# A change to a kernel

A Trainium2 kernel in raw Bass. Each change is traced through the code before it is run; then its result is given, and at the end why.

## The inputs

The reference program's inputs, by name, type and shape:

~~~text
x: float32 [4, 256, 256]
cond_2048: float32 [4, 256]
L0_cond_W_emb: float32 [256, 512]
L0_cond_b_emb: float32 [512]
L0_cond_g_norm: float32 [256]
L0_cond_W_qkv: float32 [256, 768]
L0_cond_g_q: float32 [16]
L0_cond_g_k: float32 [16]
L0_cond_W_out: float32 [256, 256]
L0_attn_W_qkv: float32 [256, 768]
L0_attn_W_out: float32 [256, 256]
L0_attn_b_out: float32 [256]
L0_ffn_w_gate: float32 [256, 1024]
L0_ffn_w_up: float32 [256, 1024]
L0_ffn_w_down: float32 [1024, 256]
L1_cond_W_ih: float32 [256, 768]
L1_cond_W_hh: float32 [256, 768]
L1_cond_b_ih: float32 [768]
L1_cond_b_hh: float32 [768]
L1_attn_w_qkv: float32 [256, 768]
L1_attn_w_o: float32 [256, 256]
L1_cond2_rms_weight: float32 [256]
L1_cond2_Wk: float32 [256, 256]
L1_cond2_Wo: float32 [256, 256]
L1_cond2_ln_gamma: float32 [256]
L1_cond2_ln_beta: float32 [256]
L1_ffn_Wr: float32 [256, 1]
L1_ffn_br: float32 [1]
L1_ffn_W1: float32 [256, 1024]
L1_ffn_b1: float32 [1024]
L1_ffn_W2: float32 [1024, 256]
L1_ffn_b2: float32 [256]
~~~

## The kernel

This version passes the check below. Parts that the changes do not touch are left out, as marked.

~~~python
from contextlib import ExitStack
import numpy as np
import concourse.bass as bass
from concourse import mybir
ALU = mybir.AluOpType
ACT = mybir.ActivationFunctionType
AX = mybir.AxisListType
F32 = mybir.dt.float32
BF16 = mybir.dt.bfloat16
I32 = mybir.dt.int32
P = 128
B, S, D = 4, 256, 256
NH, HD = 16, 16
# ... lines 14 to 19 left out
HC = NH * 32 // P
# ... lines 21 to 32 left out
def shape_constants():
# ... lines 34 to 43 left out
    inv = (np.float32(1.0) / np.float32(10000.0) ** (np.arange(0, HD, 2, dtype=np.float32) / np.float32(HD))).astype(np.float32)
    for t in range(ST):
        ang = ((t * P + p).astype(np.float32)[:, None] * inv[None, :]).astype(np.float32)
# ... lines 47 to 52 left out
def build(nc, d, out):
    ctx = ExitStack()
    with ctx:
        def sb(name, shape, dt=F32):
            return ctx.enter_context(nc.sbuf_tensor(name, shape, dt))
        def psum(name, shape=(P, 512), dt=F32):
            return ctx.enter_context(nc.psum_tensor(name, list(shape), dt))
        def sem(name):
            return ctx.enter_context(nc.semaphore(name))
# ... lines 62 to 68 left out
        shared = sb("shared", [P, 4 * HC * S])
        w_kt = shared[:, 0:KC * FF].rearrange("p (c n) -> p c n", c=KC)
        w_down = shared[:, KC * FF:].rearrange("p (c n) -> p c n", c=FC)
# ... lines 72 to 96 left out
        grids = sb("grids", [P, 4 * B * S])
        grid, x0, wt0, wt1 = (grids[:, B * S * n:B * S * (n + 1)].rearrange("p (b s) -> p b s", b=B) for n in range(4))
        work = sb("work", [P, 6144])
        npair = work[:, 4096:5248]
        g_row = [a.rearrange("p (u g n) -> p u g n", u=32, g=2) for a in (big_flat[:, 0:4096], grids[:, :])]
        def part(at, *shape):
# ... lines 103 to 105 left out
            return work[:, at:at + n].rearrange(f"p ({lhs}) -> p {lhs}", **dict(zip(names, shape)))
# ... lines 107 to 115 left out
        qT = sb("qT", [P, HC, S])
# ... lines 117 to 121 left out
        prob = [work[:, 3072 + 512 * k:3584 + 512 * k] for k in range(4)] + [probs_b[:, k, :] for k in range(4)]
        oq = part(5120, NH // 4, S)
        rinv = sb("rinv", [P, ST, NH])
        o_sb = sb("o_sb", [P, ST, D])
        sums = sb("sums", [P, NT])
        rstd = sb("rstd", [P, NT])
        adaA = sb("adaA", [P, KC, B])
        adaB = sb("adaB", [P, KC, B])
        banks8 = psum("banks8", (P, 8 * 512))
        bank = [banks8[:, 512 * k:512 * (k + 1)] for k in range(8)]
        pS, pT, pO, pM = bank[0:2], bank[2:4], bank[4], bank[5:8]
        ident = cst[:, C_ID:C_ID + P]
        amax = sb("amax", [P, B * ST, 3])
        amax3 = sb("amax3", [P, 3])
        gmax = sb("gmax", [P, 3])
        scl = sb("scl", [P, 3])
        inv = sb("inv", [P, 3])
        sscale = sb("sscale", [P, 1])
        ident16 = sb("ident16", [P, P], BF16)
        as16 = lambda a: a.bitcast(BF16)
# ... lines 142 to 149 stand in the diff
        kTs = [shared[:, 1024 * n:1024 * (n + 1)].rearrange("p (g s) -> p g s", g=HC) for n in range(2)]
        qTs = [qT, shared[:, 2048:3072].rearrange("p (g s) -> p g s", g=HC)]
        qRs = [shared[:, 3072 + S * n:3072 + S * (n + 1)] for n in range(2)]
        quads = [work[:, 3072:5120], probs_b[:, :, :].rearrange("p a b -> p (a b)")]
        quad_s = banks8[:, 0:2048]
        pR, pX, pY = pM
        big_end = big_flat[:, 5120:6144]
        c_qkp = [qkp, shared[:, 0:KC * FF].rearrange("p (t h e) -> p t h e", t=ST, e=32)]
        c_vs = [v_sb, big_end.rearrange("p (t h e) -> p t h e", t=ST, e=VW)]
        c_kT = [grids[:, 1024 * n:1024 * (n + 1)].rearrange("p (g s) -> p g s", g=HC) for n in range(2)]
        c_qT = [qT, grids[:, 2048:3072].rearrange("p (g s) -> p g s", g=HC)]
        c_qR = [grids[:, 3072 + S * n:3072 + S * (n + 1)] for n in range(2)]
        c_p = [work[:, 1536 * n:1536 * (n + 1)].rearrange("p (j x) -> p j x", j=4) for n in range(2)]
        raw = part(3072, ST, 2 * D)
        turned = part(4096, ST, 2 * D)
        quad_c = quad_s.rearrange("p (j x) -> p j x", j=4)
        zero8 = sb("zero8", [P, ST, 4])
# ... lines 167 to 171 left out
        hid, sgm, kept = (work[:, FF * n:FF * (n + 1)] for n in range(3))
# ... lines 173 to 183 left out
        pre_n = sb("pre_n", [P, 16])
        nzh = sb("nzh", [P, 24])
        ld_x = sem("ld_x")
        ld_c = sem("ld_c")
        ld_w1 = sem("ld_w1")
        ld_g = sem("ld_g")
        rd_pe, rd_act, rd_dve, rd_pool = sem("rd_pe"), sem("rd_act"), sem("rd_dve"), sem("rd_pool")
        dve_step, act_step, pool_step = sem("dve_step"), sem("act_step"), sem("pool_step")
        zero_ok = sem("zero_ok")
        s_sums, s_rstd, s_xr, s_ada, s_adat = sem("s_sums"), sem("s_rstd"), sem("s_xr"), sem("s_ada"), sem("s_adat")
        s_xt, s_xtc = sem("s_xt"), sem("s_xtc")
        s_ms = sem("s_ms")
        (a_s, a_max, a_r, a_re, a_k, a_exp, a_v, a_oqc, a_ot, a_on, a_otc, a_qkv, a_qkvc, a_sq, a_ms, a_qkn, a_t, a_t0c, a_tq1c, a_tk1c,
         a_q2, a_q2x, a_q2c, a_w, a_wotc, a_wpc, a_root, a_rq) = (sem("a_" + n) for n in (
            "s max r re k exp v oqc ot on otc qkv qkvc sq ms qkn t t0c tq1c tk1c q2 q2x q2c w wotc wpc root rq").split())
        (c_s, c_m, c_r, c_re, c_k, c_e, c_v, c_oqc, c_ot, c_on, c_otc, c_pj, c_x, c_qkv, c_qc, c_vc, c_rot, c_t, c_tc, c_td) = (sem("c_" + n) for n in (
            "s m r re k e v oqc ot on otc pj x qkv qc vc rot t tc td").split())
# ... lines 201 to 208 stand in the diff
        ld_hh, ld_w3, ld_f, g_zero, g_zero5 = sem("ld_hh"), sem("ld_w3"), sem("ld_f"), sem("g_zero"), sem("g_zero5")
        g_h, g_hist, g_rm, g_nm, g_zm, g_tr, g_tn, g_tz, g_sr, g_sz, g_th, g_pn, g_zh, g_gi, g_ni, g_gd, g_nd, g_act, g_g2, g_sdr, g_sdn, g_sdz, g_open, g_row0 = (sem("g_" + n) for n in (
            "h hist rm nm zm tr tn tz sr sz th pn zh gi ni gd nd act g2 sdr sdn sdz open row0").split())
        (f_wtc, f_ks, f_x3, f_x3b, f_kr, f_aexp, f_yT, f_rs8, f_lnn, f_fxc, f_wexp, f_gelu, f_pe, f_dve) = (sem("f_" + n) for n in (
            "wtc ks x3 x3b kr aexp yT rs8 lnn fxc wexp gelu pe dve").split())
        in_order = (("wt", 2), ("keys", 1), ("x3", 4), ("srow", 1), ("attb", 1), ("proj", 1), ("y", 4), ("dot", 1), ("lb", 1), ("wrow", 1), ("fx", 1), ("selT", 1),
                    ("h1", 2), ("twc", 1), ("ol", 1), ("sc", 4))
        before = {n: sum(c for _, c in in_order[:k]) for k, (n, _) in enumerate(in_order)}
        def from_pe(name, n):
            return before[name] + n
        of_dve = (("kms", 1), ("score", 1), ("sh", 1), ("att", 1), ("attd", 1), ("projc", 1), ("yd", 4), ("var", 1), ("nm", 1), ("dg", 1), ("sel", 1), ("wsh", 1), ("tw", 1),
                  ("selTc", 1), ("xw", 1), ("out", 4))
        dve_before = {n: sum(c for _, c in of_dve[:k]) for k, (n, _) in enumerate(of_dve)}
        def from_dve(name, n):
            return dve_before[name] + n
        brT = sb("brT", [P, KC, B * NBLK])
        rowv = sb("rowv", [P, 7, D])
# ... lines 226 to 241 left out
        selT = work[:, 2048:2048 + S]
        kscr, xw = (work[:, 4096 + D * n:4096 + D * (n + 1)] for n in (1, 2))
# ... lines 244 to 261 left out
        def keep_warm(n, bank):
            for _ in range(n):
                nc.tensor.matmul(bank[:, :], zero16[:, 0:P], zero16[:, :], start=True, stop=True, skip_group_check=True)
# ... lines 265 to 273 left out
        def phase1_pe(pe):
# ... lines 275 to 279 left out
            def v_in(b):
                for t in range(ST):
                    for k in range(KC):
                        mm = nc.tensor.matmul(pR[:, t * D:(t + 1) * D], xnT[:, k, b * S + t * P:b * S + (t + 1) * P], w_qkv1[:, k, 2 * D:3 * D],
                                              start=(k == 0), stop=(k == KC - 1), skip_group_check=True)
                mm.then_inc(a_qkv, 1)
            def heads_in(b, side, half):
                pe.wait_ge(a_qkn, 2 * b + 2)
                if half == 0:
# ... lines 289 to 292 left out
                    if b >= 2:
                        pe.wait_ge((a_q2x, a_q2c)[side], (b - 1, 2 * b - 3)[side])
                elif b == 0 and side == 0:
                    pe.wait_ge(a_qkvc, 3)
                out = pR if half else (pX, pY)[side]
                for c in range(2):
                    for t in range(ST):
                        h0 = side * NH + 4 * (2 * half + c)
# ... lines 301 to 303 left out
            def scores(b, g):
# ... lines 305 to 314 left out
                for t in range(ST):
                    for j in range(4):
                        r = slice(32 * j, 32 * j + 32)
                        mm = nc.tensor.matmul(bank[j][:, t * S:(t + 1) * S], qTs[b % 2][r, g, t * P:(t + 1) * P], kTs[b % 2][r, g, :],
                                              start=True, stop=True, skip_group_check=True)
                mm.then_inc(a_s, 1)
            def rows_again(b, g):
# ... lines 322 to 334 left out
                for t in range(ST):
                    mm = nc.tensor.transpose(pR[:, t * P:(t + 1) * P], qkps[b % 2][:, t, 4 * g:4 * g + 4, :].rearrange("p h e -> p (h e)"), ident)
                mm.then_inc(a_r, 1)
            def by_key(b, g):
                G = 4 * b + g
                pe.wait_ge(a_re, G + 1)
                for t in range(ST):
                    for j in range(4):
                        r = slice(32 * j, 32 * j + 32)
                        mm = nc.tensor.matmul(bank[j][:, t * S:(t + 1) * S], kTs[b % 2][r, g, t * P:(t + 1) * P], qRs[G % 2][r, :],
                                              start=True, stop=True, skip_group_check=True)
                mm.then_inc(a_k, 1)
# ... lines 347 to 367 left out
            def out_cols(b):
                pe.wait_ge(a_on, b + 1)
                for c in range(KC):
                    for t in range(ST):
                        mm = nc.tensor.transpose(pR[:, c * S + t * P:c * S + (t + 1) * P], o_sb[:, t, c * P:(c + 1) * P], ident)
# ... lines 373 to 381 left out
            def second_v(b):
                for t in range(ST):
                    for k in range(KC):
                        mm = nc.tensor.matmul(pR[:, t * D:(t + 1) * D], oT[:, k, t * P:(t + 1) * P], w_qkv2[:, k, 2 * D:3 * D],
                                              start=(k == 0), stop=(k == KC - 1), skip_group_check=True)
                mm.then_inc(a_q2, 1)
            def fused_weights(m):
# ... lines 389 to 391 left out
                if m == 1:
                    for n in range(KC):
                        for k in range(KC):
                            mm = nc.tensor.matmul(pR[:, n * D:(n + 1) * D], oT[:, k, n * P:(n + 1) * P], w_qkv2[:, k, 2 * D:3 * D],
# ... lines 396 to 400 left out
            for k in range(KC):
                for m in range(KC):
                    mm = nc.tensor.transpose(bank[3][:, k * D + m * P:k * D + (m + 1) * P], w_out1[:, m, k * P:(k + 1) * P], ident)
            mm.then_inc(a_w, 1)
            keep_warm(6, bank[0])
            for side in range(2):
                heads_in(0, side, 0)
            for b in range(B):
# ... lines 409 to 454 left out
                if b + 1 < B:
                    for side in range(2):
                        heads_in(b + 1, side, 0)
# ... lines 458 to 471 left out
        def phase1_act(act):
            def qk_out(b, t):
# ... lines 474 to 476 left out
                nc.scalar.copy(tmp[:, t, :], (pX, pY)[t][:, :]).then_inc(a_qkvc, 1)
            def v_out(b):
                act.wait_ge(a_qkv, 3 * b + 3)
                nc.scalar.copy(vs[b % 2][:, :, :, 0:HD], pR[:, :].rearrange("p (t h e) -> p t h e", t=ST, e=HD)).then_inc(a_qkvc, 1)
            def out_of_groups(b, n):
                act.wait_ge(a_v, 4 * b + 2 * n + 2)
                nc.scalar.copy(oq[:, 2 * n:2 * n + 2, :].rearrange("p g s -> p (g s)"), pO[:, :]).then_inc(a_oqc, 1)
            def out_cols_out(b):
                act.wait_ge(a_ot, 3 * b + 3)
                nc.scalar.copy(oT[:, :, :].rearrange("p a b -> p (a b)"), pR[:, :]).then_inc(a_otc, 1)
            def second_out(b):
                act.wait_ge(a_q2, 3 * b + 2)
                nc.scalar.copy(big[:, ST * b + 1, 0:2 * D], pY[:, :]).then_inc(a_q2c, 1)
            def second_v_out(b):
                act.wait_ge(a_q2, 3 * b + 3)
                nc.scalar.copy(big[:, ST * b:ST * b + ST, 2 * D:3 * D], pR[:, :].rearrange("p (a b) -> p a b", a=ST)).then_inc(a_q2c, 1)
# ... lines 493 to 503 left out
            nc.scalar.copy(oT[:, :, :].rearrange("p a b -> p (a b)"), bank[3][:, :]).then_inc(a_wotc, 1)
            for b in range(B):
                for g in range(4):
                    if g == 0:
                        act.wait_ge(a_t, 4 * b + 3)
                        nc.scalar.activation(qTs[b % 2][:, 2:4, :].rearrange("p a b -> p (a b)"), pR[:, :], ACT.Identity, scale=g_col[:, 0:1]).then_inc(a_tq1c, 1)
# ... lines 510 to 524 left out
                    act.wait_ge(a_k, 4 * b + g + 1)
# ... lines 526 to 533 left out
        def phase1_pool(pool):
# ... lines 535 to 549 left out
                for dst, idx, w in ((gmats[b], x0, wt0), (gm1, ix1, wt1)):
                    for k in range(KC):
                        a = nc.gpsimd.tensor_scalar(dst[:, k, :], idx[:, b, :], cst[:, C_PART + k:C_PART + k + 1], None, ALU.is_equal)
                    ch.done(a)
                    for k in range(KC):
                        a = nc.gpsimd.tensor_tensor(dst[:, k, :], dst[:, k, :], w[:, b, :], ALU.mult)
                    ch.done(a)
                nc.gpsimd.tensor_tensor(gmats[b], gmats[b], gm1, ALU.add).then_inc(e_gm, 1)
                pool.wait_ge(e_gm, b + 1)
            pool.wait_ge(a_qkvc, 2)
            pool.wait_ge(a_rq, 1)
            rows_of(0, 1)
            pool.wait_ge(e_grid, 1)
            for b in range(B):
                resampling(b)
                if b + 1 < B:
                    normalised(b + 1)
            pool.wait_ge(a_qkn, 2 * B)
# ... lines 568 to 580 stand in the diff
            chain = Chain(v, dve_step, n0)
            def mean_squares(b, tiles):
                for t in tiles:
                    v.wait_ge(a_sq, 2 * b + t + 1)
                    a = nc.vector.tensor_reduce(ssq[:, t, :], sq[:, t, :].rearrange("p (h e) -> p h e", e=HD), AX.X, ALU.add)
                    chain.done(a)
                if ST - 1 in tiles:
                    nc.vector.tensor_scalar(nrm[:, :, :], ssq[:, :, :], 1.0 / HD, 1e-6, ALU.mult, ALU.add).then_inc(a_ms, 1)
            def heads_out(b):
                v.wait_ge(a_t, 4 * b + 1)
                nc.vector.tensor_scalar(qTs[b % 2][:, 0:2, :].rearrange("p a b -> p (a b)"), pX[:, :], g_col[:, 0:1], None, ALU.mult).then_inc(a_t0c, 1)
                v.wait_ge(a_t, 4 * b + 2)
                nc.vector.tensor_copy(kTs[b % 2][:, 0:2, :].rearrange("p a b -> p (a b)"), pY[:, :]).then_inc(a_t0c, 1)
            def late_keys(b):
                v.wait_ge(a_t, 4 * b + 4)
                nc.vector.tensor_copy(kTs[b % 2][:, 2:4, :].rearrange("p a b -> p (a b)"), pR[:, :]).then_inc(a_tk1c, 1)
            def out_normalised(b):
                v.wait_ge(a_ot, 3 * b + 2)
# ... lines 599 to 628 left out
            heads_out(0)
            for b in range(B):
                for g in range(4):
# ... lines 632 to 635 left out
                    if G == 3:
# ... lines 637 to 639 left out
                        nc.vector.tensor_tensor(w_qkv2[:, :, 2 * D:3 * D], w_qkv2[:, :, 2 * D:3 * D], pR[:, :].rearrange("p (m n) -> p m n", m=KC), ALU.add).then_inc(a_wpc, 1)
                    v.wait_ge(a_r, G + 1)
                    nc.vector.tensor_scalar(qRs[G % 2], pR[:, 0:S], g_col[:, 0:1], None, ALU.mult).then_inc(a_re, 1)
                    if g == 0:
                        late_keys(b)
# ... lines 645 to 656 left out
                    elif b + 1 < B:
                        heads_out(b + 1)
# ... lines 659 to 663 left out
            largest_of(NT - 2, slice(0, 2))
            v.wait_ge(a_q2c, 2 * B - 1)
            largest_of(NT - 1, slice(0, 2))
            v.wait_ge(a_q2c, 2 * B)
            for t in range(NT - 2, NT):
                largest_of(t, slice(2, 3))
            v.sem_inc(rd_dve, 4)
            phase2_dve(v, chain.n0 + chain.n)
        LEAD, Q = 8, 4 * B
        def phase2_pe(pe):
            def heads_in(b, side):
                pe.wait_ge(p_qk, b + 1)
                if side and b:
                    pe.wait_ge(p_tc, 2 * b + 1)
                elif b >= 3:
                    pe.wait_ge(e_xgc, b - 2)
                out = pR if side and b == 0 else pX
                for g in range(4):
                    for t in range(ST):
                        h0 = side * NH + 4 * g
                        mm = nc.tensor.transpose(out.bitcast(BF16)[:, g * S + t * P:g * S + (t + 1) * P],
                                                 qkp16s[b % 2][:, t, h0:h0 + 4, :].rearrange("p h e -> p (h e)"), ident16[:, :])
                mm.then_inc(p_t, 1)
# ... lines 687 to 700 stand in the diff
                b, g = divmod(G, 4)
                pe.wait_ge(p_split, G + 1)
                if G:
                    pe.wait_ge(a_re, Q + G)
                for t in range(ST):
                    mm = nc.tensor.transpose(pY.bitcast(BF16)[:, t * P:(t + 1) * P], qkp16s[b % 2][:, t, 4 * g:4 * g + 4, :].rearrange("p h e -> p (h e)"),
                                             ident16[:, :])
                mm.then_inc(a_r, 1)
            def by_key(H):
# ... lines 710 to 722 stand in the diff
                b, g = divmod(G, 4)
                pe.wait_ge(a_exp, Q + 4 * G + 4)
                if g == 0:
                    pe.wait_ge(p_v8, b + 1)
                if g % 2 == 0 and G:
                    pe.wait_ge(a_oqc, 2 * B + G // 2)
                for t in range(ST):
                    for j in range(4):
                        mm = nc.tensor.matmul(pR[32 * j:32 * j + 32, (g % 2) * S:(g % 2 + 1) * S], vs[b % 2][:, t, 4 * g + j, :],
                                              prob[(4 * G + j) % 8][:, t * S:(t + 1) * S], start=(t == 0), stop=(t == ST - 1), skip_group_check=True)
                mm.then_inc(a_v, 1)
            def out_rows(b, t):
                if t == 0:
# ... lines 736 to 741 stand in the diff
                    pe.wait_ge(a_on, B + 2 * b + 1)
                out = bank[0] if t and b == B - 1 else pX
                for g in range(4):
                    mm = nc.tensor.transpose(out[:, g * P:(g + 1) * P], oq[:, g, t * P:(t + 1) * P], ident)
                mm.then_inc(a_ot, 1)
            def out_cols(b):
                pe.wait_ge(a_on, B + 2 * b + 2)
                for c in range(KC):
                    for t in range(ST):
                        mm = nc.tensor.transpose(pX[:, c * S + t * P:c * S + (t + 1) * P], o_sb[:, t, c * P:(c + 1) * P], ident)
                mm.then_inc(a_ot, 1)
            def resample(b, out):
                pe.wait_ge(e_gm, b + 1)
                pe.wait_ge(p_x, b + 1)
                for m in range(KC):
                    for k in range(KC):
                        mm = nc.tensor.matmul(out[:, m * S:(m + 1) * S], gmats[b][:, k, m * P:(m + 1) * P], xT[:, k, b * S:(b + 1) * S],
                                              start=(k == 0), stop=(k == KC - 1), skip_group_check=True)
                mm.then_inc(e_xg, 1)
            def projected(b):
# ... lines 762 to 766 left out
                mm.then_inc(p_proj, 1)
# ... lines 768 to 772 left out
            pe.wait_ge(p_inv, 1)
            for side in range(2):
                heads_in(0, side)
# ... lines 776 to 790 left out
                if b >= 1 and h == 7:
                    out_cols(b - 1)
                if b >= 1 and h == 9:
                    projected(b - 1)
                if b >= 1 and h == 12:
                    resample(b - 1, pX)
            values(4 * B - 1)
            keep_warm(3, bank[1])
            for t in range(ST):
                out_rows(B - 1, t)
            keep_warm(3, bank[1])
            out_cols(B - 1)
            projected(B - 1)
            keep_warm(6, bank[1])
            resample(B - 1, pY)
            pe.wait_ge(e_xg, B)
            pe.sem_inc(rd_pe, 4)
            phase3_pe(pe)
# ... lines 809 to 815 stand in the diff
                    act.wait_ge(a_ot, 3 * B + 3 * (b - 1) + 2)
                nc.scalar.copy(oq[:, 2 * n:2 * n + 2, :].rearrange("p g s -> p (g s)"), pR[:, :]).then_inc(a_oqc, 1)
            def regather(b, src):
                act.wait_ge(e_xg, b + 1)
                nc.scalar.copy(xg[:, :, :, TILE * b:TILE * (b + 1)].rearrange("p t m u -> p m t u"),
                               src[:, :].rearrange("p (m t u) -> p m t u", m=KC, t=TILES)).then_inc(e_xgc, 1)
            def out_cols_out(b):
                act.wait_ge(a_ot, 3 * B + 3 * b + 3)
                nc.scalar.copy(oT[:, :, :].rearrange("p a b -> p (a b)"), pX[:, :]).then_inc(a_otc, 1)
            def scaled(b, qs, done):
                for q in qs:
                    a = nc.scalar.activation(of_batch(b, q, q + 1), of_batch(b, q, q + 1), ACT.Identity, scale=inv[:, q:q + 1])
                a.then_inc(done, 1)
            act.wait_ge(p_inv, 1)
            for b in range(1, 3):
# ... lines 831 to 837 stand in the diff
            for H in range(B * NH):
                b, h = divmod(H, NH)
                act.wait_ge(a_k, Q + H + 1)
                if H >= 8:
                    act.wait_ge(a_v, Q + H // 4 - 1)
                nc.scalar.activation(prob[H % 8], bank[3 + H % 2], ACT.Exp, scale=sscale[:, 0:1]).then_inc(a_exp, 1)
                if b + 1 < B and h in (0, 2):
                    heads_out(b + 1, h // 2)
                if b >= 1 and h == 1:
                    out_of_groups(b - 1, 1)
                if h == 9:
                    out_of_groups(b, 0)
                if b >= 1 and h == 7:
                    out_cols_out(b - 1)
                if b >= 1 and h == 12:
                    regather(b - 1, pX)
            out_of_groups(B - 1, 1)
            out_cols_out(B - 1)
# ... lines 856 to 864 left out
        def phase2_pool(pool):
            ch = Chain(pool, pool_step, 1)
            def pushed(b, q0, q1):
                pool.wait_ge((p_e, p_ev)[q0 == 2], b + 1)
# ... lines 869 to 871 left out
            def rounded_qk(b):
                if b >= 2:
                    pool.wait_ge(a_r, Q + 4 * b - 4)
                    ch.done(nc.gpsimd.memset(qkp16s[b % 2][:, :, 0:NH, HD:HD + 3], 0.0))
                for t in range(ST):
                    a = nc.gpsimd.tensor_tensor(qkp16s[b % 2][:, t, :, 0:HD], of_batch(b, 0, 2)[:, t, :].rearrange("p (h e) -> p h e", e=HD),
                                                exps(b, 0, 2)[:, t, :].rearrange("p (h e) -> p h e", e=HD), ALU.subtract)
                a.then_inc(p_qk, 1)
            def rounded_v(b):
                if b >= 2:
                    pool.wait_ge(a_v, Q + 4 * b - 4)
                for t in range(ST):
                    a = nc.gpsimd.tensor_tensor(vs[b % 2][:, t, :, 0:HD], of_batch(b, 2, 3)[:, t, :].rearrange("p (h e) -> p h e", e=HD),
                                                exps(b, 2, 3)[:, t, :].rearrange("p (h e) -> p h e", e=HD), ALU.subtract)
                a.then_inc(p_v8, 1)
            def split(G):
                b, g = divmod(G, 4)
                h = slice(4 * g, 4 * g + 4)
                part_of = lambda n: qkp16s[b % 2][:, :, h, HD + n]
                pool.wait_ge(a_max, Q + 4 * G + 4)
                ch.done(nc.gpsimd.tensor_tensor(part_of(0), nraw[:, :, h], zero8[:, :, :], ALU.add))
# ... lines 893 to 898 stand in the diff
                split(4 * b)
                if b == 0:
                    pushed(0, 2, 3)
                    rounded_v(0)
                if b + 1 < B:
                    pushed(b + 1, 2, 3)
                split(4 * b + 1)
                if b + 1 < B:
                    rounded_v(b + 1)
                split(4 * b + 2)
                if b + 2 < B:
                    pushed(b + 2, 0, 2)
                split(4 * b + 3)
                if b + 2 < B:
                    rounded_qk(b + 2)
            pool.wait_ge(p_v8, B)
            pool.wait_ge(p_qk, B)
            for a in g_row:
                nc.gpsimd.memset(a[:, :, :, :], 0.0).then_inc(g_row0, 1)
            pool.wait_ge(p_split, 4 * B)
            pool.sem_inc(rd_pool, 4)
            phase3_pool(pool, ch.n0 + ch.n)
        def phase2_dve(v, n1):
            chain = Chain(v, dve_step, n1)
            v.wait_ge(e_gm, B)
            def exponents(b, q0, q1, done):
                e, y = exps(b, q0, q1), of_batch(b, q0, q1)
                if b >= 2:
                    v.wait_ge((p_qk, p_v8)[q0 == 2], b - 1)
                chain.done(nc.vector.tensor_scalar(e.bitcast(I32), y.bitcast(I32), EXP_BITS, None, ALU.bitwise_and))
                return nc.vector.tensor_scalar(e, e, 2.0 ** -6, 1.5 * 2.0 ** 20, ALU.max, ALU.mult).then_inc(done, 1)
            def top(H):
                b, h = divmod(H, NH)
                v.wait_ge(a_s, Q + H + 1)
# ... lines 933 to 938 stand in the diff
                    v.wait_ge(a_k, Q + 4 * G - 4)
                nc.vector.tensor_copy(qR16s[G % 2], pY.bitcast(BF16)[:, 0:S]).then_inc(a_re, 1)
            def out_normalised(b, t):
                v.wait_ge(a_ot, 3 * B + 3 * b + t + 1)
                x = (bank[0] if t and b == B - 1 else pX)[:, :].rearrange("p (h e) -> p h e", e=32)
                chain.done(nc.vector.reciprocal(rinv[:, t, :], x[:, :, HD]))
                if b and t == 0:
                    v.wait_ge(a_ot, 3 * B + 3 * b)
                nc.vector.scalar_tensor_tensor(o_sb[:, t, :].rearrange("p (h e) -> p h e", e=HD), x[:, :, 0:HD], scl[:, 2:3], bcast_heads(rinv[:, t, :]),
                                               ALU.mult, ALU.mult).then_inc(a_on, 1)
            def projected_out(b):
                v.wait_ge(p_proj, b + 1)
                for c in range(KC):
                    a = nc.vector.scalar_tensor_tensor(xT[:, c, b * S:(b + 1) * S], pX[:, c * S:(c + 1) * S], b_out2[:, c:c + 1],
                                                       xT[:, c, b * S:(b + 1) * S], ALU.add, ALU.add)
                a.then_inc(p_x, 1)
            nc.vector.tensor_reduce(amax3[:, :], amax[:, :, :].rearrange("p t g -> p g t"), AX.X, ALU.max).then_inc(s_am, 1)
            v.wait_ge(s_gmax, 1)
            chain.done(nc.vector.tensor_reduce(gmax[0:3, 0:1], pX[0:3, 0:P], AX.X, ALU.max))
            nc.vector.tensor_copy(tw[0:3, :], gmax[0:3, 0:1].broadcast_to([3, P])).then_inc(s_am, 1)
            v.wait_ge(s_gmax, 2)
            chain.done(nc.vector.tensor_scalar(scl[:, :], pX[:, S:S + 3], 1.0 / FP8_MAX, None, ALU.mult))
            nc.vector.reciprocal(inv[:, :], scl[:, :]).then_inc(p_inv, 1)
            chain.done(nc.vector.scalar_tensor_tensor(sscale[:, :], scl[:, 0:1], float(HD) ** -0.5, scl[:, 1:2], ALU.mult, ALU.mult))
            v.wait_ge(p_inv, 1)
            for q in range(2):
                a = nc.vector.tensor_scalar(of_batch(0, q, q + 1), of_batch(0, q, q + 1), inv[:, q:q + 1], None, ALU.mult)
            chain.done(a)
# ... lines 967 to 981 stand in the diff
                    top(H + LEAD)
                if H % 4 == 2 and 0 <= H + 2 < B * NH:
                    rows_out((H + 2) // 4)
                if H in (-6, -3):
                    v.wait_ge(p_yv, (H + 6) // 3 + 1)
                    exponents((H + 6) // 3, 2, 3, p_ev)
                if b >= 0 and b + 2 < B and h == 2:
                    v.wait_ge(p_y, b + 2)
                    exponents(b + 2, 0, 2, p_e)
# ... lines 991 to 996 stand in the diff
                    projected_out(b - 1)
            for t in range(ST):
                out_normalised(B - 1, t)
            projected_out(B - 1)
            v.wait_ge(p_x, B)
            v.sem_inc(rd_dve, 4)
            phase3_dve(v, chain.n0 + chain.n)
        bank_r, bank_n, bank_z = pS[0], pS[1], pT[0]
        bank_a, bank_b, bank_c, bank_d, bank_x = pT[1], pO, pM[0], pM[1], pM[2]
        zr, zz, signs = bank_x[:, 0:16], bank_x[:, 16:208], bank_x[:, 208:210]
        def h_at(t):
            return 24 * (0 if t == 0 else 1 + (t - 1) % RING)
        def h_col(t, c):
            return h_ring[:, h_at(t):h_at(t) + 24].rearrange("p (b x) -> p b x", b=B)[:, :, 3 * c + 2]
        def blocks(a, e, w=2):
            return a.rearrange("p (r m x) -> p m r x", r=32, m=KC, x=w)[:, :, :, e]
        def every(a, e, w=2):
# ... lines 1014 to 1021 left out
        def phase3_pe(pe):
            def hidden_in(tile, n, up, ks=range(KC)):
# ... lines 1024 to 1032 left out
                bank = ((bank_d, bank_b), (bank_c, bank_a))[n][up]
                for k in ks:
                    mm = nc.tensor.matmul(bank[:, :], xg[:, tile, k, :], w_gate[:, k, n * 512:(n + 1) * 512] if not up else w_up[2 * k + n],
# ... lines 1036 to 1078 left out
            def gate(t, bank, g, seed, done):
                pe.wait_ge(seed, t + 1)
                for c in range(KC):
                    for j in range(4):
                        mm = nc.tensor.matmul(bank[32 * j:32 * j + B, 0:64], h_col(t, c),
# ... lines 1084 to 1103 left out
            for bank in (bank_r, bank_n, bank_z):
                mm = nc.tensor.matmul(bank[:, 0:64], zero16[:, 0:P], zero16[:, 0:64], start=True, stop=True, skip_group_check=True)
# ... lines 1106 to 1129 left out
        def phase3_act(act):
# ... lines 1131 to 1135 left out
            def gate_copy(tile, n):
                nc.scalar.copy(hid[:, 512 * n:512 * (n + 1)], (bank_d, bank_c)[n][:, :]).then_inc(e_gc, 1)
            def up_copy(tile, n):
# ... lines 1139 to 1141 left out
                nc.scalar.copy(kept[:, 512 * n:512 * (n + 1)], (bank_b, bank_a)[n][:, :]).then_inc(e_uc, 1)
            def by_hidden_out(tile, n):
# ... lines 1144 to 1146 left out
                nc.scalar.copy(keptT[:, 4 * n:4 * n + 4, :].rearrange("p c s -> p (c s)"), (bank_c, bank_d)[n][:, :]).then_inc(e_trc, 1)
# ... lines 1148 to 1154 left out
            def seed(bank, rows, done):
                return nc.scalar.copy(bank[:, 0:64], rows).then_inc(done, 1)
# ... lines 1157 to 1367 left out
        AT = (slice(0, P), slice(P, 3 * P))
# ... lines 1369 to 1378 left out
        def phase5_pe(pe):
# ... lines 1380 to 1397 left out
            def head_tile(out, b, side, half, t):
                for c in range(2):
                    h0 = side * NH + 4 * (2 * half + c)
                    mm = nc.tensor.transpose(out[:, c * S + t * P:c * S + (t + 1) * P], c_qkp[b % 2][:, t, h0:h0 + 4, :].rearrange("p h e -> p (h e)"), ident)
                return mm
            def heads_in(b, side, half):
                if half == 0 and side == 0:
# ... lines 1405 to 1411 left out
                elif side == 0:
# ... lines 1413 to 1418 left out
                for t in range(ST):
                    mm = head_tile((pX, pY)[side], b, side, half, t)
                mm.then_inc(c_t, 1)
            def scores(G):
# ... lines 1423 to 1428 left out
                for n in range(2):
                    if G:
                        pe.wait_ge(c_e, 2 * G - 1 + n)
                    for j in (2 * n, 2 * n + 1):
                        for t in range(ST):
                            nc.tensor.matmul(bank[j][:, AT[t].stop - P:AT[t].stop], ident16[:, :], later16[:, :], start=(t == 0), stop=False, skip_group_check=True)
                for t in range(ST):
                    for j in range(4):
                        r = slice(32 * j, 32 * j + 32)
                        mm = nc.tensor.matmul(bank[j][:, AT[t]], c_qT[b % 2][r, g, t * P:(t + 1) * P], c_kT[b % 2][r, g, 0:P * (t + 1)],
                                              start=False, stop=True, skip_group_check=True)
                mm.then_inc(c_s, 1)
            def rows_again(G):
# ... lines 1442 to 1446 left out
                for n, t in enumerate((1, 0)):
                    pe.wait_ge(c_m, 2 * G + n + 1)
                    mm = nc.tensor.transpose(pR[:, t * P:(t + 1) * P], c_qkp[b % 2][:, t, 4 * g:4 * g + 4, :].rearrange("p h e -> p (h e)"), ident)
                mm.then_inc(c_r, 1)
            def by_key(G):
                b, g = divmod(G, 4)
                for t in range(ST):
                    for j in range(4):
                        nc.tensor.matmul(bank[j][:, AT[t].stop - P:AT[t].stop], later16[:, :], ident16[:, :], start=(t == 0), stop=False, skip_group_check=True)
                pe.wait_ge(c_re, G + 1)
                for t in range(ST):
                    for k in range(t + 1):
                        for j in range(4):
                            r = slice(32 * j, 32 * j + 32)
                            o = AT[t].start + k * P
                            mm = nc.tensor.matmul(bank[j][:, o:o + P], c_kT[b % 2][r, g, k * P:(k + 1) * P], c_qR[G % 2][r, t * P:(t + 1) * P],
# ... lines 1463 to 1490 left out
            def out_cols(b):
                pe.wait_ge(c_on, 2 * b + 2)
                for c in range(KC):
                    for t in range(ST):
                        mm = nc.tensor.transpose((pX if b + 1 < B else pR)[:, c * S + t * P:c * S + (t + 1) * P], o_sb[:, t, c * P:(c + 1) * P], ident)
# ... lines 1496 to 1511 left out
            for n, w in enumerate((wk, wo)):
                for hc in range(KC):
                    for kc in range(KC):
                        mm = nc.tensor.transpose(bank[n][:, hc * D + kc * P:hc * D + (kc + 1) * P], w[:, kc, hc * P:(hc + 1) * P], ident)
                mm.then_inc(f_pe, 1)
            keep_warm(6, bank[2])
            pe.wait_ge(c_vc, 1)
            for t in range(ST):
                pe.wait_ge(c_rot, t + 1)
                if t:
# ... lines 1522 to 1525 left out
                    head_tile(pR, 0, 0, 1, 1).then_inc(c_t, 1)
                    head_tile(pO, 0, 1, 1, 1).then_inc(c_t, 1)
                else:
                    head_tile(pR, 0, 0, 1, 0)
                    head_tile(pO, 0, 1, 1, 0)
                    keep_warm(6, bank[2])
            keep_warm(3, bank[2])
# ... lines 1533 to 1562 left out
            keep_warm(3, bank[0])
            for t in range(ST):
                out_rows(B - 1, t)
            keep_warm(4, bank[0])
            out_cols(B - 1)
            keep_warm(3, bank[0])
# ... lines 1569 to 1572 left out
        def phase5_act(act):
            def qk_out(b, t):
# ... lines 1575 to 1577 left out
                nc.scalar.copy(raw[:, t, :], (pX, pY)[t][:, :]).then_inc(c_qc, 1)
            def v_out(b):
# ... lines 1580 to 1582 left out
                nc.scalar.copy(c_vs[b % 2][:, :, :, 0:HD], (pY if b else pO)[:, :].rearrange("p (t h e) -> p t h e", t=ST, e=HD)).then_inc(c_vc, 1)
            def heads_out(b, side, half, src):
                act.wait_ge(c_t, 4 * b + 2 * half + side + 1)
                if b >= 2 and half == 0:
                    act.wait_ge(c_k, 4 * b - 4)
                nc.scalar.copy((c_qT, c_kT)[side][b % 2][:, 2 * half:2 * half + 2, :].rearrange("p g s -> p (g s)"), src[:, :]).then_inc(c_tc, 1)
            def out_of_groups(b, n):
# ... lines 1590 to 1592 left out
                nc.scalar.copy(oq[:, 2 * n:2 * n + 2, :].rearrange("p g s -> p (g s)"), pO[:, :]).then_inc(c_oqc, 1)
            def out_cols_out(b):
# ... lines 1595 to 1597 left out
                nc.scalar.copy(oT[:, :, :].rearrange("p a b -> p (a b)"), (pX if b + 1 < B else pR)[:, :]).then_inc(c_otc, 1)
            def exps(G):
# ... lines 1600 to 1602 left out
                for j in (slice(0, 2), slice(2, 4)):
# ... lines 1604 to 1606 left out
            for n, w in enumerate((wkT, woT)):
                act.wait_ge(f_pe, from_pe("wt", n + 1))
                nc.scalar.copy(w[:, :, :], bank[n].rearrange("p (a b) -> p a b", a=KC)).then_inc(f_wtc, 1)
            for half in range(2):
                heads_out(0, 1, half, (pY, pO)[half])
            for G in range(4 * B):
                b, g = divmod(G, 4)
                if g == 0 and b:
                    heads_out(b, 0, 1, pX)
                    heads_out(b, 1, 1, pY)
                if g == 1 and b + 1 < B:
                    qk_out(b + 1, 1)
                if g == 3 and b + 1 < B:
                    heads_out(b + 1, 0, 0, pX)
                    heads_out(b + 1, 1, 0, pY)
# ... lines 1622 to 1651 left out
        def phase5_dve(v, n3):
# ... lines 1653 to 1658 left out
            def rows_out(G):
# ... lines 1660 to 1662 left out
                nc.vector.tensor_copy(c_qR[G % 2][:, :], pR[:, 0:S]).then_inc(c_re, 1)
# ... lines 1664 to 1691 left out
            for half in range(2):
                v.wait_ge(c_t, 2 * half + 1)
                nc.vector.tensor_copy(c_qT[0][:, 2 * half:2 * half + 2, :].rearrange("p g s -> p (g s)"), (pX, pR)[half][:, :]).then_inc(c_td, 1)
# ... lines 1695 to 1715 left out
        def phase6_pe(pe):
# ... lines 1717 to 1752 left out
            of = lambda t: slice(TOPK * (t // ST), TOPK * (t // ST + 1))
# ... lines 1754 to 1782 left out
            for t in range(ST):
                for b in range(B):
                    r = slice(TOPK * b, TOPK * (b + 1))
# ... lines 1786 to 1788 left out
        def phase6_act(act):
# ... lines 1790 to 1792 left out
            for n in range(4):
                act.wait_ge(f_pe, from_pe("x3", n + 1))
                nc.scalar.copy(x3[:, 2 * n:2 * n + 2, :], (pS[0], pS[1], pT[0], pT[1])[n][:, :].rearrange("p (a b) -> p a b", a=2)).then_inc(f_x3, 1)
# ... lines 1796 to 1824 left out
        def phase6_dve(v, n4):
# ... lines 1826 to 1846 left out
            v.wait_ge(f_pe, from_pe("proj", 1))
# ... lines 1848 to 1869 left out
            unused = lambda n: work[:, FF + n * D:FF + (n + 1) * D]
# ... lines 1871 to 2093 left out
~~~

## The check

Each version is built for the chip and then run in the instruction-level simulator with its race detector on. The run must end, and the outputs must be finite and agree with the reference within bounds. A version can fail by a data race, a semaphore race, a deadlock, NaN or inf, wrong values, a read of memory that it has not written, or a refusal by the build. The simulator fills memory that was never written with NaN and refuses most reads of bytes that still belong to an earlier tile.

## Change 1, to the kernel above

~~~diff
--- before.py
+++ after.py
@@ -142,8 +142,10 @@
         qkp16s = [as16(qkp[:, :, :, :].rearrange("p t h e -> p (t h e)"))[:, ST * 2 * NH * 32 * n:ST * 2 * NH * 32 * (n + 1)].rearrange("p (t h e) -> p t h e", t=ST, e=32)
                   for n in range(2)]
         qT16s = [as16(qT[:, :, :].rearrange("p c s -> p (c s)"))[:, HC * S * n:HC * S * (n + 1)].rearrange("p (c s) -> p c s", c=HC) for n in range(2)]
-        kT16s = [as16(shared[:, HC * S // 2 * n:HC * S // 2 * (n + 1)]).rearrange("p (c s) -> p c s", c=HC) for n in range(2)]
-        qR16s = [as16(shared[:, HC * S + S // 2 * n:HC * S + S // 2 * (n + 1)]) for n in range(2)]
+        k_home = (work[:, 0:4 * HC * S // 2], shared[:, 0:4 * HC * S // 2])
+        k16s = [[as16(a[:, HC * S // 2 * j:HC * S // 2 * (j + 1)]) for j in range(4)] for a in k_home]
+        q_rows = sb("q_rows", [P, 2, S], BF16)
+        qR16s = [q_rows[:, n, :] for n in range(2)]
         e16s = [grids[:, ST * 3 * D * n:ST * 3 * D * (n + 1)] for n in range(2)]
         qkps = [qkp, w_gate[:, :, :].rearrange("p c n -> p (c n)").rearrange("p (t h e) -> p t h e", t=ST, e=32)]
         vs = [v_sb, work[:, 2048:3072].rearrange("p (t h e) -> p t h e", t=ST, e=VW)]
@@ -201,8 +203,8 @@
         s_out = sem("s_out")
         ld_b, ld_ud, ld_w2 = sem("ld_b"), sem("ld_ud"), sem("ld_w2")
         s_am, s_gmax = sem("s_am"), sem("s_gmax")
-        (p_const, p_inv, p_y, p_yv, p_e, p_ev, p_qk, p_v8, p_t, p_tc, p_split, p_proj, p_x) = (sem("p_" + n) for n in (
-            "const inv y yv e ev qk v8 t tc split proj x").split())
+        (p_const, p_inv, p_y, p_yv, p_e, p_ev, p_qk, p_v8, p_t, p_tc, p_kd, p_split, p_proj, p_x) = (sem("p_" + n) for n in (
+            "const inv y yv e ev qk v8 t tc kd split proj x").split())
         (e_grid, e_gm, e_xg, e_xgc, e_gate, e_up, e_gc, e_uc, e_hid, e_kept0, e_kept1, e_tr, e_trc, e_dn, e_x2, p_step, gm_step) = (sem("e_" + n) for n in (
             "grid gm xg xgc gate up gc uc hid kept0 kept1 tr trc dn x2 pstep gmstep").split())
         e_kept = (e_kept0, e_kept1)
@@ -568,13 +570,14 @@
             nc.gpsimd.tensor_copy(ident16[:, :], ident).then_inc(p_const, 1)
             nc.gpsimd.tensor_copy(later16[:, :], cst[:, C_CAUS:C_CAUS + P]).then_inc(p_const, 1)
             nc.gpsimd.memset(zero8[:, :, :], 0.0).then_inc(p_const, 1)
+            nc.gpsimd.memset(k_home[0], 0.0).then_inc(p_const, 1)
             pool.wait_ge(a_r, 4 * B - 4)
             pool.wait_ge(a_t, 4 * B - 4)
             nc.gpsimd.memset(qkp[:, :, :, :], 0.0).then_inc(p_const, 1)
-            pool.wait_ge(p_const, 4)
+            pool.wait_ge(p_const, 5)
             for a in qkp16s:
                 nc.gpsimd.memset(a[:, :, NH:2 * NH, HD:HD + 3], 1.0).then_inc(p_const, 1)
-            pool.wait_ge(p_const, 6)
+            pool.wait_ge(p_const, 7)
             pool.sem_inc(rd_pool, 4)
             phase2_pool(pool)
         def phase1_dve(v, n0):
@@ -687,14 +690,14 @@
             def scores(H):
                 b, h = divmod(H, NH)
                 g, j = divmod(h, 4)
-                r = slice(32 * j, 32 * j + 32)
                 if H >= 3:
                     pe.wait_ge(a_max, Q + H - 2)
                 if h == 0:
                     pe.wait_ge(p_tc, 2 * b + 2)
+                    pe.wait_ge(p_kd, b + 1)
                 keep_warm(2 if H < LEAD else 0, bank[H % 3])
                 for t in range(ST):
-                    mm = nc.tensor.matmul(bank[H % 3][:, t * S:(t + 1) * S], qT16s[b % 2][r, g, t * P:(t + 1) * P], kT16s[b % 2][r, g, :],
+                    mm = nc.tensor.matmul(bank[H % 3][:, t * S:(t + 1) * S], qT16s[b % 2][:, g, t * P:(t + 1) * P], k16s[b % 2][j][:, g * S:(g + 1) * S],
                                           start=True, stop=True, skip_group_check=True)
                 mm.then_inc(a_s, 1)
             def rows_again(G):
@@ -710,13 +713,12 @@
                 b, h = divmod(H, NH)
                 g, j = divmod(h, 4)
                 G = H // 4
-                r = slice(32 * j, 32 * j + 32)
                 if j == 0:
                     pe.wait_ge(a_re, Q + G + 1)
                 if H >= 2:
                     pe.wait_ge(a_exp, Q + H - 1)
                 for t in range(ST):
-                    mm = nc.tensor.matmul(bank[3 + H % 2][:, t * S:(t + 1) * S], kT16s[b % 2][r, g, t * P:(t + 1) * P], qR16s[G % 2][r, :],
+                    mm = nc.tensor.matmul(bank[3 + H % 2][:, t * S:(t + 1) * S], k16s[b % 2][j][:, g * S + t * P:g * S + (t + 1) * P], qR16s[G % 2],
                                           start=True, stop=True, skip_group_check=True)
                 mm.then_inc(a_k, 1)
             def values(G):
@@ -736,6 +738,7 @@
                     pe.wait_ge(a_oqc, 2 * B + 2 * b + 2)
                     if b + 2 < B:
                         pe.wait_ge(p_tc, 2 * b + 6)
+                        pe.wait_ge(p_kd, b + 3)
                     else:
                         pe.wait_ge(e_xgc, b)
                 elif b + 1 < B:
@@ -809,7 +812,14 @@
         def phase2_act(act):
             def heads_out(b, side):
                 act.wait_ge(p_t, 2 * b + side + 1)
-                nc.scalar.copy((qT16s, kT16s)[side][b % 2].rearrange("p g s -> p (g s)"), pX.bitcast(BF16)).then_inc(p_tc, 1)
+                if side == 0:
+                    nc.scalar.copy(qT16s[b % 2].rearrange("p g s -> p (g s)"), pX.bitcast(BF16)).then_inc(p_tc, 1)
+                else:
+                    act.wait_ge(p_const, 4 if b == 0 else 8)
+                    for j in range(2 if b else 1):
+                        r = slice(32 * j, 32 * j + 32)
+                        a = nc.scalar.copy(k16s[b % 2][j][r, :], (pX if b else pR).bitcast(BF16)[r, :])
+                    a.then_inc(p_tc, 1)
             def out_of_groups(b, n):
                 act.wait_ge(a_v, Q + 4 * b + 2 * n + 2)
                 if n == 0 and b:
@@ -831,7 +841,8 @@
                 scaled(b, (0, 1), p_y)
             for b in range(2):
                 scaled(b, (2,), p_yv)
-            heads_out(0, 0)
+            for side in range(2):
+                heads_out(0, side)
             scaled(3, (0, 1), p_y)
             for b in range(2, B):
                 scaled(b, (2,), p_yv)
@@ -893,6 +904,8 @@
                 ch.done(nc.gpsimd.tensor_tensor(nraw[:, :, h], nraw[:, :, h], part_of(0), ALU.subtract))
                 ch.done(nc.gpsimd.tensor_tensor(part_of(1), nraw[:, :, h], zero8[:, :, :], ALU.add))
                 nc.gpsimd.tensor_tensor(part_of(2), nraw[:, :, h], part_of(1), ALU.subtract).then_inc(p_split, 1)
+            pool.wait_ge(a_k, Q)
+            nc.gpsimd.memset(k_home[1], 0.0).then_inc(p_const, 1)
             pushed(1, 0, 2)
             rounded_qk(1)
             for b in range(B):
@@ -933,6 +946,13 @@
                 if b and h % 4 == 0:
                     v.wait_ge(p_split, 4 * (b - 1) + h // 4 + 1)
                 nc.vector.tensor_reduce(nraw[:, :, h], bank[H % 3].rearrange("p (t k) -> p t k", t=ST), AX.X, ALU.max, negate=True).then_inc(a_max, 1)
+            def late_keys(b):
+                v.wait_ge(p_t, 2 * b + 2)
+                v.wait_ge(p_const, 4 if b == 0 else 8)
+                for j in range(2 if b else 1, 4):
+                    r = slice(32 * j, 32 * j + 32)
+                    a = nc.vector.tensor_copy(k16s[b % 2][j][r, :], (pX if b else pR).bitcast(BF16)[r, :])
+                a.then_inc(p_kd, 1)
             def rows_out(G):
                 v.wait_ge(a_r, Q + G + 1)
                 if G >= 2:
@@ -967,15 +987,14 @@
             exponents(0, 0, 2, p_e)
             v.wait_ge(p_e, 1)
             chain.done(nc.vector.tensor_tensor(of_batch(0, 0, 2), of_batch(0, 0, 2), exps(0, 0, 2), ALU.add))
-            v.wait_ge(p_const, 6)
+            v.wait_ge(p_const, 7)
             for t in range(ST):
                 a = nc.vector.tensor_tensor(qkp16s[0][:, t, :, 0:HD], of_batch(0, 0, 2)[:, t, :].rearrange("p (h e) -> p h e", e=HD),
                                             exps(0, 0, 2)[:, t, :].rearrange("p (h e) -> p h e", e=HD), ALU.subtract)
             a.then_inc(p_qk, 1)
             v.wait_ge(p_y, 1)
             exponents(1, 0, 2, p_e)
-            v.wait_ge(p_t, 2)
-            nc.vector.tensor_copy(kT16s[0].rearrange("p g s -> p (g s)"), pR.bitcast(BF16)).then_inc(p_tc, 1)
+            late_keys(0)
             for H in range(-LEAD, B * NH):
                 b, h = divmod(H, NH)
                 if H + LEAD < B * NH:
@@ -991,6 +1010,8 @@
                 if b >= 0 and b + 2 < B and h == 8:
                     v.wait_ge(p_yv, b + 3)
                     exponents(b + 2, 2, 3, p_ev)
+                if b >= 0 and b + 1 < B and h == 3:
+                    late_keys(b + 1)
                 if b >= 1 and h in (4, 6):
                     out_normalised(b - 1, (h - 4) // 2)
                 if b >= 1 and h == 10:
~~~

### Trace

1. Hunks in order.
- Memory: `kT16s` (two blocks in `shared`) becomes `k16s`, four planes in each of `k_home[0]` = `work[:, 0:2048]` and `k_home[1]` = `shared[:, 0:2048]`. `qR16s` moves from `shared` to the new `q_rows`.
- Semaphores: `p_kd` is added.
- `phase1_pool`: a memset of `k_home[0]` on `p_const`; waits 4 and 6 become 5 and 7.
- `scores`, `by_key`: operands cover 128 partitions; `scores` also waits on `p_kd`.
- `out_rows`: a `p_kd` wait.
- `phase2_act`: the keys copy covers bands `j` 0 (b=0) or 0,1; `heads_out(0, 1)` is added.
- `phase2_pool`: a memset of `k_home[1]` after `a_k >= Q`.
- `phase2_dve`: `late_keys` copies the remaining bands from pR or pX, once before the loop and at `h == 3`; the old copy of `kT16s[0]` goes.

2. Shapes. HC = 16*32/128 = 4, S = 256, so `4 * HC * S // 2` = 2048 fp32 words. Plane j takes words 512j to 512j+512, which is 1024 bf16 = 4 groups of 256. The source `pX.bitcast(BF16)[r, :]` is 32 x 1024, and so is the destination. `g * S + t * P` ends at 3*256+128+128 = 1024, inside the plane. `q_rows` adds 1024 bytes per partition, a small growth whose total cannot be formed. The named semaphores come to roughly 150, under the 256 on the core, of which some are reserved.

3. Is the product the same? Head h = 4g+j sits at partitions 32j to 32j+31 of group g. Plane j holds keys only in that band and zeros elsewhere, so contraction over 128 partitions adds 0 times the other three heads' queries. Those must be finite: `qT16s` is written whole from pX, and `qR16s[G % 2]` whole from pY. In `by_key` the other heads' split columns meet zeros too. The head's own ones at HD to HD+2 arrive with the transposed key band. Later batches rewrite only band j of plane j, so the zeros survive. Values agree.

4. Who zeroes the planes before the reads? Pool's `p_const` runs: ident16 1, later16 2, zero8 3, `k_home[0]` 4, qkp 5, two ones-memsets 7, `k_home[1]` 8. Copies wait for 4 (b=0) or 8. One engine makes all increments. The Trainium skill's GPSIMD page says a core starts the next instruction after its share of the previous one, so count 4 cannot come from the fifth memset while the fourth is unfinished on some core. PE gets the zeros through `p_tc` and `p_kd`, both signalled after those waits. DVE's `p_const` wait of 7 equals the old 6 plus one.

5. Does the memset of `work[:, 0:2048]` race with phase 1? Printed phase 1 views of `work` start higher: `quads` at 3072, `vs[1]` at 2048 to 3072, `oq` at 5120. Homes of `tmp` and `sq` are left out. If they lie low, the memset follows `pool.wait_ge(a_qkn, 2 * B)`, normalisation of all batches, and `a_ms` is signalled after DVE's reduction of `sq`. In phase 2 the printed code places nothing else below 2048. `hid` and `sgm` are phase 3 names, and the last `k_home[0]` readers have b = 2. Nothing printed conflicts; unseen views remain.

6. Does the memset of `shared[:, 0:2048]` race? Phase 1's `kTs` lie there. `by_key` signals `a_k` 16 times in phase 1, and `pool.wait_ge(a_k, Q)` with Q = 16 waits for the last, which follows the scores on PE. `qTs[1]` and `qRs` lie above 2048. `w_kt` takes the same range, and the old code already kept keys and rows in its first 1280 words.

7. Overwriting keys of batch b-1 with b+1. ACT writes at h=2 of batch b, after `a_k` reached Q+16b+3, past all of b-1. DVE's `late_keys(b+1)` waits `p_t` 2b+4. That transpose waited for `p_tc` 2b+3, signalled by ACT at h=0 after `a_k` Q+16b+1. So batch b-1's readers are done on that path as well.

8. PSUM reuse. pR after `late_keys(0)`: `scores(0)` waits `p_tc` 2 and `p_kd` 1, ahead of `values(0)`. pX for batch 1: `scores(16)` waits `p_kd` 2, ahead of batch 2's transposes. pX for batches 2 and 3: `out_rows(0, 0)` waits `p_kd` 3 and `out_rows(1, 0)` waits 4, matching `late_keys(2)` and `late_keys(3)`. Transposes for side 1 wait on `p_tc`, whose side 0 copy is ACT's alone.

9. Do ACT and DVE collide in one bank? They may read pX together: ACT partitions 0-63, DVE 64-127; for pR, ACT 0-31 and DVE 32-127 in separate copies. The Trainium skill's PSUM page reports that different quadrants of one bank run clean. No quadrant is shared, and destinations are disjoint by partition. Each operand starts on a 32 boundary with matching input and output quadrants.

10. Can `late_keys` or its waits deadlock? For b=0: PE transposes both sides after `p_qk` 1, with pX and pR apart. ACT copies side 0, then its band of side 1; DVE reaches `late_keys(0)` after `p_y` 1 and `p_e`. ACT signals that first `p_y` in the scaling it issues before `heads_out(0, 0)`, so there is no cycle. Later, DVE at H=16b+3 has run `top(16b+11)` and waits `p_t` 2b+4. ACT's h=2 wait for the same transpose blocks exp 16b+3, and `by_key(16b+5)` needs that exp, so PE must already issue the transpose before it. Meanwhile scores up to 16b+13 need `a_max` of at most Q+16b+11; DVE has given Q+16b+12. `scores(16b+16)` waits `p_kd` b+2 at about h=8, after DVE's h=3.

11. `out_rows(b-1, 0)` in batch b also waits `p_kd` b+2, so `top(16b+11)` must not depend on a score behind it. The calling lines of PE's loop are left out. DVE's matching `out_normalised` is at h=4, and PE's `projected` at 9 pairs with DVE at 10, which suggests h=3 or later with `scores(H + LEAD)` ahead. A call at h=2 would close a cycle, but no printed line shows one.

12. Buffer `q_rows`: `rows_out` keeps its `a_k` Q+4G-4 wait from G=2, so by_key of G-2 is finished before overwrite. `by_key` waits `a_re` Q+G+1. PE reads only written bytes.

13. Weighing. Layout, zeroing, counts and bank reuse close on printed lines. The riskiest new access is DVE's copy from pX beside ACT's, closed by the disjoint quadrants and by `pe.wait_ge(p_kd, b + 3)`. What remains is the unseen place of `out_rows` (deadlock) and unseen views of low `work` (race). The forecast is a pass.

Verdict before the run: it passes the check (chance of passing: 72 in 100).

### Result

The version passed the check. It also gave the right result on a Trainium2 chip.

## Why change 1 passed

A near version failed with a data race:

~~~text
RaceCondition: Single-core race (core 0)
WRITE(grids) without proper synchronization with prior op READ(grids) which is PE instruction #1199, but this WRITE is only synchronized with PE instructions through #1189.
Prior Instruction I-1835 :  PE Matmult out=[dt.float32@banks8_set+2304:[[4096, 128], [1, 256]]] in=[dt.bfloat16@grids_set+6144:[[8192, 128], [1, 256]], dt.bfloat16@shared_set+1664:[[8192, 128], [1, 128]]] start_tensor_calc=True stop_tensor_calc=True tile_size=(128, 128) tile_position=(0, 0)  update:S[a_k]++1
Current Instruction I-15072 :  PL Memset out=[dt.float32@grids_set:[[4096, 128], [1, 4096]]] mode=Const constant=0  update:S[g_row0]++1
~~~

From that version to this one:

~~~diff
--- before.py
+++ after.py
@@ -145,5 +145,6 @@
         k_home = (work[:, 0:4 * HC * S // 2], shared[:, 0:4 * HC * S // 2])
         k16s = [[as16(a[:, HC * S // 2 * j:HC * S // 2 * (j + 1)]) for j in range(4)] for a in k_home]
-        qR16s = [as16(grids[:, 3072 + S // 2 * n:3072 + S // 2 * (n + 1)]) for n in range(2)]
+        q_rows = sb("q_rows", [P, 2, S], BF16)
+        qR16s = [q_rows[:, n, :] for n in range(2)]
         e16s = [grids[:, ST * 3 * D * n:ST * 3 * D * (n + 1)] for n in range(2)]
         qkps = [qkp, w_gate[:, :, :].rearrange("p c n -> p (c n)").rearrange("p (t h e) -> p t h e", t=ST, e=32)]
~~~

The place most easily broken is the storage of `qR16s`. The new `k_home[1]` takes `shared[:, 0:2048]`, which covers the rows' old words 1024 to 1279, so they had to move.

At the end of `phase2_pool`, after `p_v8` and `p_qk` reach B, Pool clears both views in `g_row`; the second is the whole of `grids`. The last `split` waits only for `a_max` Q+64. That proves every score is reduced, but `scores` runs LEAD = 8 heads ahead of `by_key`, so late `by_key` matmuls may still be reading.

The near version kept the rows at `grids[:, 3072 + ...]`. Its message names that pair: a Matmult reading `grids_set+6144` in bf16, which is word 3072 (`qR16s[0]`), and updating `a_k`, against the Memset of 4096 words updating `g_row0`. The key offset 1664 = 1024+640 gives j=1, g=2, t=1 of an odd batch, likely b=3, head 57. Pool was ordered only through PE #1189, not #1199.

Here `q_rows = sb("q_rows", [P, 2, S], BF16)` is separate storage, so that memset cannot touch rows in use. The deciding rule is in the code and the message: a write needs a wait covering every earlier reader of those bytes on another engine. Key reads of `work` and `shared` lie outside both memsets. A chip run was right too.

The trace in hindsight. The forecast was right. Step 12 came nearest the deciding place: it closed the reuse of `q_rows` between groups by `a_k` Q+4G-4, and the separate buffer does the rest. It never asked which later writer the new home must avoid, so the Pool memset of `grids` in `g_row` goes unmentioned; step 13 ranked the pX copy as riskiest instead. Steps 4, 7, 8 and 10 recount correctly: `p_const` 8, `p_tc` 2b+3, `p_kd` 3 and 4, `a_max` Q+16b+12. Steps 5 and 11 rested on left-out lines: other views of low `work`, and the call of `out_rows`. The pass settles both doubts for the simulator.

To carry over. When a change moves an operand to another buffer, check the next phase's early clears of that buffer against the operand's last reader, especially where one engine's wait covers the scores but not the matmuls that trail them by LEAD heads.
